# A change to a kernel

A Trainium2 kernel in raw Bass. Each change is traced through the code before it is run; then its result is given, and at the end why.

## The inputs

From the reference program:

~~~python
kernel_name = 'mk_xattn_ffn_d4_seqx_r8_0f51ea'
~~~

The reference program's inputs, by name, type and shape:

~~~text
x: float32 [32, 64, 128]
ctx_1024: float32 [32, 64, 128]
mask_BxS2_bf1: bool [32, 64]
mask_BxSxS2_bk0: bool [32, 64, 64]
L0_xattn_Wq: float32 [128, 128]
L0_xattn_bq: float32 [128]
L0_xattn_Wk: float32 [128, 128]
L0_xattn_bk: float32 [128]
L0_xattn_Wv: float32 [128, 128]
L0_xattn_bv: float32 [128]
L0_xattn_Wo: float32 [128, 128]
L0_xattn_bo: float32 [128]
L0_ffn_w1: float32 [128, 512]
L0_ffn_b1: float32 [512]
L0_ffn_w2: float32 [512, 128]
L0_ffn_b2: float32 [128]
L1_xattn_ln_gamma: float32 [128]
L1_xattn_ln_beta: float32 [128]
L1_xattn_w_q: float32 [128, 1024]
L1_xattn_w_kv: float32 [128, 2048]
L1_xattn_w_out: float32 [1024, 128]
L1_xattn_b_out: float32 [128]
L1_xattn_gate: float32 [1]
L1_ffn_router_w: float32 [128, 14]
L1_ffn_router_b: float32 [14]
L1_ffn_shared_w1: float32 [2, 128, 128]
L1_ffn_shared_b1: float32 [2, 128]
L1_ffn_shared_w2: float32 [2, 128, 128]
L1_ffn_shared_b2: float32 [2, 128]
L1_ffn_routed_w1: float32 [14, 128, 128]
L1_ffn_routed_b1: float32 [14, 128]
L1_ffn_routed_w2: float32 [14, 128, 128]
L1_ffn_routed_b2: float32 [14, 128]
L2_xattn_Wg: float32 [128, 8]
L2_xattn_bg: float32 [8]
L2_xattn_W1: float32 [8, 128, 512]
L2_xattn_b1: float32 [8, 512]
L2_xattn_W2: float32 [8, 512, 128]
L2_xattn_b2: float32 [8, 128]
L2_ffn_w_router: float32 [8, 128]
L2_ffn_w_gate: float32 [8, 352, 128]
L2_ffn_w_up: float32 [8, 352, 128]
L2_ffn_w_down: float32 [8, 128, 352]
L3_xattn_Wq: float32 [128, 128]
L3_xattn_Wk: float32 [128, 128]
L3_xattn_Wv: float32 [128, 128]
L3_xattn_Wo: float32 [128, 128]
L3_ffn_w_gate: float32 [384, 128]
L3_ffn_w_up: float32 [384, 128]
L3_ffn_w_down: float32 [128, 384]
~~~

## The kernel

This version passes the check below. Parts that the changes do not touch are left out, as marked.

~~~python
from contextlib import ExitStack
import concourse.bass as bass
from concourse import mybir
ALU = mybir.AluOpType
ACT = mybir.ActivationFunctionType
F32 = mybir.dt.float32
F32R = mybir.dt.float32r
U8 = mybir.dt.uint8
U32, I32 = mybir.dt.uint32, mybir.dt.int32
AX = mybir.AxisListType.X
P = 128
B, S, D = 32, 64, 128
TOK = B * S
NT = TOK // P
GT = 4
NG = NT // GT
# ... lines 17 to 41 left out
class Layer:
    def __init__(self):
        self.tensor = self.vector = self.scalar = self.gpsimd = self.sync = None
        self.done = None
# ... lines 46 to 51 left out
class Signal:
    def __init__(self, sem, base):
        self.sem, self.base = sem, base
# ... lines 55 to 63 left out
class Shared:
    def __init__(self, nc, ctx):
        self.nc, self.ctx, self.counted = nc, ctx, {}
    def sb(self, name, shape, dt=F32):
        return self.ctx.enter_context(self.nc.sbuf_tensor(name, shape, dt))
    def ps(self, name, shape, dt=F32):
        return self.ctx.enter_context(self.nc.psum_tensor(name, shape, dt))
    def sem(self, name):
        return self.ctx.enter_context(self.nc.semaphore(name))
    def counted_semaphore(self, name, total):
        if not total:
            return Signal(None, 0)
        name = CONTINUED.get(name, name)
        sem, base = self.counted.get(name) or (self.sem(name), 0)
        self.counted[name] = (sem, base + total)
        return Signal(sem, base)
class Norm:
    def __init__(self, sh, sb, tag, m, kind="norm"):
        self.st, self.mv = sb(f"{tag}_stats", [P, 2, 6]), sb(f"{tag}_meanvar", [P, 2, 2])
        self.ve, self.rs = sb(f"{tag}_vareps", [P, 2, 1]), sb(f"{tag}_rstd", [P, 2, 1])
        self.stats_chain = sh.counted_semaphore(f"{kind}_stats_chain", 2 * NT)
        self.var_ready = sh.counted_semaphore(f"{kind}_var_ready", NT)
        self.rstd_ready = sh.counted_semaphore(f"{kind}_rstd_ready", NT)
        self.nhalf, self.passed = m.nhalf, m.passed
    def stats(self, dve, x, t, p):
        if past(t, 2):
            dve.wait_ge(*self.rstd_ready(t - 1))
        dve.bn_stats(self.st[:, p, :], x).then_inc(self.stats_chain.sem, 1)
        dve.wait_ge(*self.stats_chain(2 * t + 1))
        apart(dve, self)
        dve.bn_aggr(self.mv[:, p, :], self.st[:, p, :]).then_inc(self.stats_chain.sem, 1)
        dve.wait_ge(*self.stats_chain(2 * t + 2))
        dve.tensor_scalar(self.ve[:, p, :], self.mv[:, p, 1:2], EPS, None, ALU.add).then_inc(self.var_ready.sem, 1)
    def rstd(self, pool, t, p, applied):
        pool.wait_ge(*self.var_ready(t + 1))
        if past(t, 2):
            pool.wait_ge(*applied(t - 1))
        pool.tensor_tensor(self.rs[:, p, :], self.ve[:, p, :], self.nhalf[:, :], ALU.pow).then_inc(self.rstd_ready.sem, 1)
    def apply(self, dve, out, x, t, p):
        dve.wait_ge(*self.rstd_ready(t + 1))
        return dve.tensor_scalar(out, x, self.mv[:, p, 0:1], self.rs[:, p, 0:1], ALU.subtract, ALU.mult)
class NormAll:
    def __init__(self, sh, m, split):
        self.seen = sh.counted_semaphore("all_stats", NT)
        self.aggregated = sh.counted_semaphore("all_aggregated", NT)
        self.var_ready = sh.counted_semaphore("all_var_ready", NG)
        self.rstd_ready = sh.counted_semaphore("all_rstd_ready", NG)
        self.xn_ready = sh.counted_semaphore("all_xn_ready", NG)
        self.xnT_ps = sh.counted_semaphore("all_xnT_in_psum", NG)
        self.xnT_ready = sh.counted_semaphore("all_xnT_ready", NG)
        self.split_ready = sh.counted_semaphore("all_xnT_split", NG if split else 0)
        self.m, self.split = m, split
        self.bank = m.banks[0]
        self.route = None
    def tile_stats(self, dve, t):
        out = self.m.stats[:, bass.ds(t, 1), :].rearrange("p o s -> p (o s)")
        dve.bn_stats(out, tile_of(self.m.X, t)).then_inc(self.seen.sem, 1)
    def stats(self, dve, g, seen=False):
        m = self.m
        ts = slice(g * GT, (g + 1) * GT)
        if not seen:
            for t in range(g * GT, (g + 1) * GT):
                self.tile_stats(dve, t)
        dve.wait_ge(*self.seen(g * GT + GT))
        for t in range(g * GT, (g + 1) * GT):
            dve.bn_aggr(m.meanvar[:, t, :], m.stats[:, t, :]).then_inc(self.aggregated.sem, 1)
        dve.wait_ge(*self.aggregated(g * GT + GT))
        dve.tensor_scalar(m.vareps[:, ts], m.meanvar[:, ts, 1], EPS, None, ALU.add).then_inc(self.var_ready.sem, 1)
    def rstd(self, pool, g):
        m = self.m
        ts = slice(g * GT, (g + 1) * GT)
        pool.wait_ge(*self.var_ready(g + 1))
        pool.tensor_tensor(m.rstd[:, ts], m.vareps[:, ts], m.nhalf[:, :].broadcast_to([P, GT]),
                           ALU.pow).then_inc(self.rstd_ready.sem, 1)
    def apply(self, dve, g):
        m = self.m
        dve.wait_ge(*self.rstd_ready(g + 1))
        for i in range(GT):
            t = g * GT + i
            ap = dve.tensor_scalar(m.xn[:, t, :], m.X[:, t, :], m.meanvar[:, t, 0:1], m.rstd[:, t:t + 1],
                                   ALU.subtract, ALU.mult)
        ap.then_inc(self.xn_ready.sem, 1)
    def turn(self, pe, g):
        pe.wait_ge(*self.xn_ready(g + 1))
        if g:
            pe.wait_ge(*self.xnT_ready(g))
        for i in range(GT):
            tr = pe.transpose(self.bank[:, i * P:(i + 1) * P], self.m.xn[:, g * GT + i, :], self.m.ident[:, :])
        tr.then_inc(self.xnT_ps.sem, 1)
    def evacuate(self, act, g):
        act.wait_ge(*self.xnT_ps(g + 1))
        cols = slice(g * GW, (g + 1) * GW)
        if self.split:
            act.activation(self.split[0][:, cols], self.bank, ACT.Copy)
        act.activation(self.m.XNT[:, cols], self.bank, ACT.Copy).then_inc(self.xnT_ready.sem, 1)
    def low_part(self, pool, g):
        pool.wait_ge(*self.xnT_ready(g + 1))
# ... lines 161 to 166 stand in the diff
    scale = float(dh) ** -0.5
    L = Layer()
# ... lines 169 to 175 stand in the diff
            xnT = sb("xnT", [P, 2, P])
        qT = sb("qT", [P, 2, P])
        kT = sb("kT", [P, 2, P])
        ctx1 = sb("ctx1", [P, 2, P])
# ... lines 180 to 190 left out
    signal = sh.counted_semaphore
    MC = RC = 2 if masked else 1
    vones = signal("vones_set", 5)
    if not early:
        xn_ready, xnT_ready, xnT_ps = signal("xn_ready", NT), signal("xnT_ready", NT), signal("xnT_in_psum", NT)
    L.norm = norm
# ... lines 197 to 207 left out
    def tensor(pe):
# ... lines 209 to 216 left out
        def turn_x(t, p):
            pe.wait_ge(*xn_ready(t + 1))
# ... lines 219 to 222 left out
            pe.transpose(J0[:, 0:P], xn[:, p, :], m.ident[:, :]).then_inc(xnT_ps.sem, 1)
# ... lines 224 to 291 left out
        def step(n, p):
            q = 1 - p
            if not early and live(n - 1):
# ... lines 295 to 306 left out
                queries(n - 1, q, not live(n))
            if live(n - 3):
                weigh_values(n - 3, q)
            if live(n - 4):
# ... lines 311 to 319 stand in the diff
            if bias is None:
                act.activation(dst, src, ACT.Copy).then_inc(done.sem, 1)
            else:
                act.activation(dst, src, ACT.Identity, bias=bias).then_inc(done.sem, 1)
        def values(t, p):
# ... lines 325 to 329 left out
            for u in range(2):
                rows = slice(u * S, (u + 1) * S)
                act.activation(vbd[rows, p, :, u::2, 0:dh], J1[rows, 0:P].rearrange("p (b c d) -> p b c d", b=2, d=dh),
                               ACT.Copy).then_inc(v_ready.sem, 1)
        def step(n, p):
            q = 1 - p
            if not early and live(n - 1):
# ... lines 337 to 352 left out
            if live(n - 4):
# ... lines 354 to 356 left out
                evac(oT[:, p, :], J2[:, 0:P], oT_ps, t + 1, oT_ready, bias["v"])
            if live(n - 1):
# ... lines 359 to 361 left out
                evac(qT[:, q, :], J0[:, 0:P], q_ps, t + 1, q_ready, bias["q"])
            if live(n - 2):
                act.wait_ge(*sub_ready(n - 1))
                pr = prob[:, p].rearrange("p h k -> p (h k)")
                act.activation(pr, pr, ACT.Exp, scale=scale).then_inc(prob_ready.sem, 1)
            if live(n - 2):
                values(n - 2, p)
# ... lines 369 to 377 stand in the diff
            for a in range(2):
                pool.wait_ge(*vones(1 + 2 * u + a))
                pool.memset(vbd[u * S:(u + 1) * S, a, :, u::2, dh:dh + 1], 1.0).then_inc(vones.sem, 1)
        pool.wait_ge(*vones(5))
        if not early:
            m.begin(pool, start)
        def step(n, p):
            if not early and live(n + 1):
                norm.rstd(pool, n + 1, 1 - p, xn_ready)
            if live(n):
# ... lines 388 to 400 left out
                if bias["o"] is not None:
                    if isinstance(t, int) and t == 0:
                        pool.wait_ge(*m.weights0)
                    pool.wait_ge(*xn_ready(t + 1))
                    xt = tile_of(m.X, t)
                    pool.tensor_tensor(xt, xt, bias["o"], ALU.add).then_inc(x_plus_bias.sem, 1)
        if not early:
# ... lines 408 to 415 stand in the diff
            if live(n - 5):
                t = n - 5
                dve.wait_ge(*out_ps(t + 1))
                if bias["o"] is not None:
                    dve.wait_ge(*x_plus_bias(t + 1))
                xt = tile_of(m.X, t)
# ... lines 422 to 455 left out
            if not early and live(n):
                if past(n, 2):
                    dve.wait_ge(*xnT_ps(n - 1))
                norm.apply(dve, xn[:, p, :], tile_of(m.X, n), n, p).then_inc(xn_ready.sem, 1)
# ... lines 460 to 468 left out
def wide_head_attention(sh, m, tag, start, w):
    nc = sh.nc
    dh = 64
    scale = float(dh) ** -0.5
    L = Layer()
    with ExitStack() as scope:
        def sb(name, shape, dt=F32):
            return scope.enter_context(nc.sbuf_tensor(f"{tag}_{name}", shape, dt))
# ... lines 477 to 479 left out
        xn = sb("xn", [P, 2, P])
# ... lines 481 to 501 left out
    signal = sh.counted_semaphore
    x1_ready, xn_ready, xnT_ready, xnT_ps = signal("x1_ready", NT), signal("xn_ready", NT), signal("xnT_ready", NT), signal("xnT_in_psum", NT)
# ... lines 504 to 513 left out
    def tensor(pe):
        m.begin(pe, start)
        pe.wait_ge(*m.dispatch.owner_ready(1))
# ... lines 517 to 539 left out
        def turn_x(t, p):
            pe.wait_ge(*xn_ready(t + 1))
# ... lines 542 to 545 left out
            pe.transpose(J0[:, 0:P], xn[:, p, :], m.ident[:, :]).then_inc(xnT_ps.sem, 1)
# ... lines 547 to 632 left out
    def scalar(act):
        m.begin(act, start)
        def step(n, p):
            q = 1 - p
            if live(n - 1):
# ... lines 638 to 641 left out
                act.activation(xnT[:, q, :], J0[:, 0:P], ACT.Identity, bias=w["beta"],
                               scale=w["gamma"]).then_inc(xnT_ready.sem, 1)
            if live(n - 3):
# ... lines 645 to 647 left out
                for half in range(2):
                    act.wait_ge(*probT_ps(2 * t + half + 1))
                    act.activation(probT[:, q, 4 * half:4 * half + 4, :].rearrange("p c q -> p (c q)"),
                                   pP[:, half, :], ACT.Copy).then_inc(probT_ready.sem, 1)
            if live(n - 1):
# ... lines 653 to 655 left out
                for j in range(2):
                    act.wait_ge(*q_ps(2 * t + j + 1))
                    act.activation(qT[:, q, 4 * j:4 * j + 4, :].rearrange("p c q -> p (c q)"), (J1, J0)[j],
                                   ACT.Copy).then_inc(q_ready.sem, 1)
            if live(n - 4):
# ... lines 661 to 663 left out
                for j in range(2):
                    act.wait_ge(*oT_ps(2 * t + j + 1))
                    act.activation(oT[:, p, 4 * j:4 * j + 4, :].rearrange("p c q -> p (c q)"), pP[:, j, :],
                                   ACT.Copy).then_inc(oT_ready.sem, 1)
            if live(n):
# ... lines 669 to 671 left out
                for j in range(2):
                    act.wait_ge(*k_ps(2 * t + j + 1))
                    act.activation(kT[:, p, 4 * j:4 * j + 4].rearrange("p c b k -> p (c b k)"), (J1, J0)[j],
                                   ACT.Copy).then_inc(k_ready.sem, 1)
            if live(n - 2):
                act.wait_ge(*sub_ready(n - 1))
                pr = prob[:, p].rearrange("p h k -> p (h k)")
                act.activation(pr, pr, ACT.Exp, scale=scale).then_inc(prob_ready.sem, 1)
# ... lines 680 to 695 left out
    def vector(dve):
        m.begin(dve, start)
        def step(n, p):
            q = 1 - p
            if live(n):
                outer.apply(dve, x1[:, p, :], tile_of(m.X, n), n, p).then_inc(x1_ready.sem, 1)
# ... lines 702 to 711 left out
            if live(n):
                if past(n, 2):
                    dve.wait_ge(*xnT_ps(n - 1))
                inner.apply(dve, xn[:, p, :], x1[:, p, :], n, p).then_inc(xn_ready.sem, 1)
# ... lines 716 to 735 left out
                dve.scalar_tensor_tensor(out=xt, in0=tmp[:, p, :], scalar=w["gate"], in1=xt, op0=ALU.mult,
                                         op1=ALU.add).then_inc(x_done.sem, 1)
# ... lines 738 to 753 left out
def experts(sh, m, tag, start, spec):
    nc = sh.nc
    E, C, gated, router, ER = spec["E"], spec["C"], spec.get("gated"), spec.get("router"), spec.get("ER", 0)
# ... lines 757 to 762 left out
        def sb(name, shape, dt=F32):
            return scope.enter_context(nc.sbuf_tensor(f"{tag}_{name}", shape, dt))
# ... lines 765 to 781 left out
    norm = NormAll(sh, m, (XH, XL))
    xn, XNT, xn_ready, xnT_ready = m.xn, m.XNT, norm.xn_ready, norm.xnT_ready
    early, after, beside = spec.get("early"), spec.get("then_norm"), spec.get("beside")
# ... lines 785 to 787 left out
    signal = sh.counted_semaphore
# ... lines 789 to 800 left out
    a_ps, s_ready, h_ready, y_ps, combined = (signal("hidden_in_psum", units * C), signal("silu_ready", units * C if gated else 0), signal("h_ready", units * C),
                                              signal("y_in_psum", units), signal("combined", units))
    L.done = combined(units)
    L.norm = norm
# ... lines 805 to 881 left out
    norm.route = route if early and router == "ctx" else None
# ... lines 883 to 993 left out
    def scalar(act):
# ... lines 995 to 1012 left out
        def one(e, p):
            if not gated:
                act.wait_ge(*w_loaded[p](loads(e, p)))
            def first(g):
                u = NG * e + g
                for c in range(C):
# ... lines 1019 to 1025 left out
                    else:
# ... lines 1027 to 1029 left out
                        act.activation(h[:, g % 2, c, :], ring[(C * g + c) % 4], spec["func"],
                                       bias=spec["b1"][:, bass.ds(e * C + c, 1)]).then_inc(h_ready.sem, 1)
# ... lines 1032 to 1036 left out
        def middle():
            if router and spec.get("b2"):
                act.wait_ge(*gT_ps(1))
                act.activation(gT[:, :, :].rearrange("p j q -> p (j q)"), J0[:, 0:E * NT // P * P],
                               ACT.Copy).then_inc(gT_ready.sem, 1)
# ... lines 1042 to 1058 left out
    def gpsimd(pool):
# ... lines 1060 to 1076 left out
        if spec.get("residual"):
            pool.wait_ge(*xn_ready(NG))
            pool.tensor_tensor(m.X[:, :, :], m.X[:, :, :], xn[:, :, :], ALU.add).then_inc(x_plus.sem, 1)
        if not router:
            pool.wait_ge(*xn_ready(NG))
# ... lines 1082 to 1092 left out
    def vector(dve):
# ... lines 1094 to 1113 left out
        dve.wait_ge(*xn_ready(NG))
# ... lines 1115 to 1156 left out
        def one(e, p):
# ... lines 1158 to 1169 left out
            def second(e, p, g):
                u = NG * e + g
                dve.wait_ge(*y_ps(u + 1))
                if has(e, 1):
                    dve.wait_ge(*combined(u - NG + 1))
                if not router:
                    xg = m.X[:, g * GT:(g + 1) * GT, :].rearrange("p t d -> p (t d)")
                    dve.tensor_tensor(xg, xg, y_bank(e, g), ALU.add).then_inc(combined.sem, 1)
                    return
                for i in range(GT):
                    t = g * GT + i
                    st = dve.scalar_tensor_tensor(out=m.X[:, t, :], in0=y_bank(e, g)[:, i * P:(i + 1) * P],
                                                  scalar=gates[:, t, bass.ds(e, 1)], in1=m.X[:, t, :],
                                                  op0=ALU.mult, op1=ALU.add)
                st.then_inc(combined.sem, 1)
            def next_norm(g):
                dve.wait_ge(*combined(NG * e + g + 1))
# ... lines 1187 to 1200 left out
        def middle():
            if router and spec.get("b2"):
                dve.wait_ge(*combined(NG * (E - 2) - 1))
# ... lines 1204 to 1211 left out
class Dispatch:
    def __init__(self, sh, m, tag, E, like=None):
        self.m, self.E = m, E
        signal = sh.counted_semaphore
        if like is None:
            sb = sh.sb
            self.logits, self.first, self.second, self.work, self.at = (
                sb(f"route_{k}", [P, NT, E]) for k in ("logits", "first", "second", "work", "at"))
            self.both, self.upto, self.ahead = (sb(f"route_{k}", [P, E, NT]) for k in ("both", "upto", "ahead"))
            self.best, self.rowmax, self.gate = sb("route_best", [P, 2, NT]), sb("route_rowmax", [P, NT]), sb("route_gate", [P, 2, NT])
            self.ntile, self.mine = sb("route_ntile", [P, 3, E]), sb("route_mine", [P, 2, NT, E])
            self.slot, self.lane = sb("route_slot", [P, 2 * NT]), sb("route_lane", [P, 2 * NT])
            self.block = sb("route_block", [P, 2, 2 * NT])
            self.owner, self.part = sb("route_owner", [P, NB]), sb("route_part", [P, 3, NB])
            self.token_of, self.place_of = sb("route_token_of", [P, NB], U32), sb("route_place_of", [P, NB], U32)
            self.before, self.expert_f = sb("route_before", [1, NTILE, E]), sb("route_expert_f", [1, NTILE])
            self.expert = sb("route_expert", [1, NTILE], I32)
            self.blk = sb("route_is_block", [P, CH, NB])
            self.A, self.Bm = sb("route_A", [P, 2, CH, NB], F32R), sb("route_B", [P, 2, CH, P], F32R)
        else:
            self.logits, self.first, self.second, self.work, self.at = (
                like.logits, like.first, like.second, like.work, like.at)
            self.both, self.upto, self.ahead = like.both, like.upto, like.ahead
            self.best, self.rowmax, self.gate, self.ntile, self.mine = like.best, like.rowmax, like.gate, like.ntile, like.mine
            self.slot, self.lane, self.block, self.owner, self.part = like.slot, like.lane, like.block, like.owner, like.part
            self.token_of, self.place_of, self.before = like.token_of, like.place_of, like.before
            self.expert_f, self.expert, self.blk, self.A, self.Bm = like.expert_f, like.expert, like.blk, like.A, like.Bm
        self.lg_ps, self.lg_read = signal("route_logits_in_psum", NG), signal("route_logits_read", 1)
        self.chain = signal(f"{tag}_chain", 100)
        self.links = 0
        self.both_ready, self.ranks_ps = signal("route_both_ready", 1), signal("route_ranks_in_psum", 1)
        self.ab_ready, self.ab_used = signal("route_ab_ready", NCH), signal("route_ab_used", NCH)
        self.owner_ready, self.token_ready, self.place_ready = signal("route_owner_ready", 1), signal("route_token_ready", 1), signal("route_place_ready", 1)
        self.expert_ready = signal("route_expert_ready", 1)
        self.exp_in, self.exp_out, self.gate_ready = signal("route_exp_in", 1), signal("route_exp_out", 1), signal("route_gate_ready", 1)
# ... lines 1247 to 1257 left out
        E, m, link, work = self.E, self.m, self.link, self.work
# ... lines 1259 to 1286 left out
    def gate_exps(self, act):
        act.wait_ge(*self.exp_in(1))
        act.activation(self.gate[:, 1, :], self.gate[:, 1, :], ACT.Exp).then_inc(self.exp_out.sem, 1)
    def gates(self, dve):
# ... lines 1291 to 1293 left out
        dve.tensor_tensor(self.gate[:, 1, :], self.gate[:, 1, :], self.gate[:, 0, :], ALU.mult
                          ).then_inc(self.gate_ready.sem, 1)
    def rank_products(self, pe, bank):
        E = self.E
# ... lines 1298 to 1305 left out
        E, link = self.E, self.link
# ... lines 1307 to 1325 left out
        E = self.E
# ... lines 1327 to 1354 left out
    def table(self, act, bank):
        act.wait_ge(*self.ab_used(NCH))
        act.activation(self.owner[:, :], bank[:, 0:NB], ACT.Copy).then_inc(self.owner_ready.sem, 1)
# ... lines 1358 to 1368 left out
class NormRows(NormAll):
    def __init__(self, sh, m):
        self.seen = sh.counted_semaphore("all_stats", NT)
        self.aggregated = sh.counted_semaphore("all_aggregated", NT)
        self.var_ready = sh.counted_semaphore("all_var_ready", NG)
        self.rstd_ready = sh.counted_semaphore("all_rstd_ready", NG)
        self.xn_ready = sh.counted_semaphore("all_xn_ready", NG)
        self.m, self.route = m, None
    def turn(self, pe, g):
        pass
class TurnedWeights:
    def __init__(self, sh, sb, E, C):
        self.first, self.last = sb("E3_first", [P, E, 2 * C * P]), sb("E3_last", [P, E, C, D])
        self.E, self.C = E, C
        self.zeroed = sh.counted_semaphore("E3_raw_zeroed", 1)
        self.raw_here = [sh.counted_semaphore(f"routed_raw_here{k}", 80 * (E // 2)) for k in range(2)]
        self.in_psum, self.ready = sh.counted_semaphore("routed_w_turned_in_psum", 3 * E), sh.counted_semaphore("routed_w_turned", 3 * E)
# ... lines 1386 to 1409 left out
    def keep(self, act, q):
# ... lines 1411 to 1414 left out
        act.activation(dst, self.bank[:, 0:n], ACT.Copy).then_inc(self.ready.sem, 1)
def dispatched_experts(sh, m, tag, start, spec):
    nc = sh.nc
    E, C, gated, disp = spec["E"], spec["C"], spec.get("gated"), spec["dispatch"]
    W1, W2, back, turns = spec["w1"], spec["w2"], spec["back"], spec.get("turns")
    L = Layer()
    with ExitStack() as scope:
        def sb(name, shape, dt=F32):
            return scope.enter_context(nc.sbuf_tensor(f"{tag}_{name}", shape, dt))
        xg, XT = sb("rows", [P, 4, D]), sb("XT", [P, 2, TILE])
        h, y = sb("h", [P, 2, C, TILE]), sb("y", [P, 3, D])
        WE = sb("weights", [P, 2, W1.shape[2]])
        if gated:
# ... lines 1428 to 1434 stand in the diff
    signal = sh.counted_semaphore
    def uses(n, k):
        return (NTILE + n - 1 - k) // n
    rows_stored = signal("routed_rows_stored", 16 * NG)
    x_here = [signal(f"routed_rows_here{k}", 16 * uses(4, k)) for k in range(4)]
    xT_ps, xT_ready = signal("routed_rows_turned", NTILE), signal("routed_rows_split", NTILE)
    a_ps, h_ready, s_ready = signal("routed_hidden_in_psum", (2 if gated else 1) * NTILE), signal("routed_hidden", NTILE), signal("routed_silu", NTILE if gated else 0)
    w_ready = signal("routed_weights_ready", NTILE)
# ... lines 1443 to 1449 stand in the diff
    def turned_at(n):
        return n - 2 if turns and 0 <= n - 2 < 3 * turns.E else None
    def sync(sp):
        for g in range(NG):
            sp.wait_ge(*xn_ready(g + 1))
            sp.dma_start(rows[g * GW:(g + 1) * GW, :].rearrange("(t p) d -> p t d", p=P),
                         m.xn[:, g * GT:(g + 1) * GT, :]).then_inc(rows_stored.sem, 16)
# ... lines 1457 to 1462 left out
        for g in range(NG):
            for k in range(2):
                at = k * TOK + g * GW
# ... lines 1466 to 1473 stand in the diff
                pe.wait_ge(*norm.xnT_ready(g + 1))
                disp.logit_products(pe, J1, m.XNT, spec["wr"], g)
            disp.rank_products(pe, J1)
            for j in range(NCH):
                disp.table_products(pe, J1, j)
            pe.wait_ge(*disp.owner_ready(1))
        m.begin(pe, start)
        pe.wait_ge(*disp.expert_ready(1))
# ... lines 1482 to 1505 left out
        def second(i):
            p = i % 2
            e = pe.value_load(disp.expert[0:1, i:i + 1], min_val=0, max_val=E - 1)
# ... lines 1509 to 1517 left out
        for i in range(NTILE):
            first(i)
            if i + 1 < NTILE:
                turn(i + 1)
            if i >= 1:
                second(i - 1)
# ... lines 1524 to 1538 stand in the diff
        def rows_turned(i):
            act.wait_ge(*xT_ps(i + 1))
            if i >= 2:
                act.wait_ge(*a_ps(2 * i - 2))
            act.activation(XT[:, i % 2, :], T[i % 2][:, 0:P], ACT.Copy).then_inc(xT_ready.sem, 1)
        def weights(i):
            e = act.value_load(disp.expert[0:1, i:i + 1], min_val=0, max_val=E - 1)
            if i >= 2:
                act.wait_ge(*a_ps(2 * i - 2))
            act.activation(WE[:, i % 2, :], W1[:, bass.ds(e, 1), :].rearrange("p o f -> p (o f)"), ACT.Copy).then_inc(w_ready.sem, 1)
# ... lines 1549 to 1555 left out
        def hidden(i):
            p = i % 2
            e = act.value_load(disp.expert[0:1, i:i + 1], min_val=0, max_val=E - 1)
# ... lines 1559 to 1561 left out
            for c in range(C):
                ac = act.activation(h[:, p, c, :], m.banks[2 + i % 3][:, c * P:(c + 1) * P], spec["func"],
                                    bias=spec["b1"][:, bass.ds(e * C + c, 1)])
            ac.then_inc(h_ready.sem, 1)
        if gated:
# ... lines 1567 to 1574 left out
                    rows_turned(i + 1)
            disp.gate_exps(act)
        else:
            for i in range(NTILE):
# ... lines 1579 to 1587 stand in the diff
        pool.wait_ge(*disp.token_ready(1))
        pool.wait_ge(*rows_stored(16 * NG))
        def fetch(i):
            if i >= 4:
                pool.wait_ge(*xT_ps(i - 3))
            pool.indirect_dma_start(out=xg[:, i % 4, :], out_offset=None, in_=rows[:, :],
                                    in_offset=bass.IndirectOffsetOnAxis(ap=disp.token_of[:, i:i + 1], axis=0)
                                    ).then_inc(x_here[i % 4].sem, 16)
        def send(i):
            pool.wait_ge(*y_out(i + 1))
            if i == 0:
                pool.wait_ge(*disp.place_ready(1))
            pool.indirect_dma_start(out=yrows[:, :], in_=y[:, i % 3, :], in_offset=None,
                                    out_offset=bass.IndirectOffsetOnAxis(ap=disp.place_of[:, i:i + 1], axis=0)
                                    ).then_inc(y_sent[i % 3].sem, 16)
        for i in range(3):
            fetch(i)
        for i in range(NTILE + 2):
            if i + 3 < NTILE:
# ... lines 1607 to 1614 stand in the diff
            disp.experts_of_tiles(dve)
            for j in range(NCH):
                disp.places(dve, j)
            disp.indices(dve)
        m.begin(dve, start)
        dve.wait_ge(*disp.expert_ready(1))
# ... lines 1621 to 1625 left out
        def weights(i):
            e = dve.value_load(disp.expert[0:1, i:i + 1], min_val=0, max_val=E - 1)
# ... lines 1628 to 1639 left out
        def output(i):
# ... lines 1641 to 1647 left out
            else:
                dve.tensor_tensor(y[:, i % 3, :], Y[i % 2][:, 0:P],
                                  spec["b2all"][:, bass.ds(e, 1), :].rearrange("p o d -> p (o d)"), ALU.add
# ... lines 1651 to 1655 left out
        for i in range(NTILE):
# ... lines 1657 to 1663 left out
            if "prepare" in spec and i >= 4:
                spec["prepare"](dve, i - 4)
        output(NTILE - 1)
        disp.gates(dve)
        dve.wait_ge(*disp.gate_ready(1))
# ... lines 1669 to 1687 stand in the diff
    nc = sh.nc
    C = 3
    K = C * NG
    QMAX = 32767.0
    L = Layer()
    with ExitStack() as scope:
        def sb(name, shape, dt=F32):
            return scope.enter_context(nc.sbuf_tensor(f"{tag}_{name}", shape, dt))
        G, U, SG = (sb(name, [P, K, GW]) for name in ("gate", "up", "sig"))
        am = sb("amax", [P, 5, 2 * K])
        a1, b1 = sb("amax_rows", [P, 5]), sb("amax_all", [P, 5])
        scale, inv = sb("scale", [P, 5]), sb("inv", [P, 5])
        by_gated = sb("gated_scale_by_qmax", [P, 1])
    J0, J1 = m.banks[0], m.banks[1]
    norm = NormAll(sh, m, None)
    xn, XNT, xn_ready, xnT_ready = m.xn, m.XNT, norm.xn_ready, norm.xnT_ready
    signal = sh.counted_semaphore
# ... lines 1705 to 1730 left out
    def tensor(pe):
        m.begin(pe, start)
        for g in range(NG):
            norm.turn(pe, g)
        pe.wait_ge(*xnT_ready(NG))
        def spread_max(r):
            pe.wait_ge(*rows_max(r + 1))
            pe.transpose(J0[0:1, 0:P], a1[:, r:r + 1], m.ident[:, :]).then_inc(turned.sem, 1)
            pe.wait_ge(*one_max(r + 1))
            pe.matmul(J1[:, 0:1], m.ones[0:1, :], b1[0:1, r:r + 1], start=True, stop=True).then_inc(spread_ps.sem, 1)
        spread_max(X_)
        def gate_up(g):
            pe.wait_ge(*x_q(g + 1))
            for j in range(2 * C):
                if not isinstance(g, int) or g >= 1:
                    pe.wait_ge(*gu_here(2 * C * g - 2 * C + j + 1))
                pe.matmul(m.banks[2 + j], w["gu"][:, j * P:(j + 1) * P], columns(XNT, g, GW), start=True,
                          stop=True).then_inc(gu_ps.sem, 1)
        gate_up(0)
        with pe.Fori(1, NG) as g:
            gate_up(g)
        for r in (G_, U_, S_, O_):
            spread_max(r)
        for g in range(NG):
            for c in range(C):
                pe.wait_ge(*o_q(C * g + c + 1))
                if c == 0 and g >= 2:
                    pe.wait_ge(*x_done(g - 1))
                for i in range(GT):
                    mm = pe.matmul(m.banks[2 + g % 2][:, i * P:(i + 1) * P], G[:, C * g + c, i * P:(i + 1) * P],
                                   w["d"][:, c * P:(c + 1) * P], start=(c == 0 and i == 0), stop=(c == C - 1),
                                   skip_group_check=True)
            mm.then_inc(y_ps.sem, 1)
    def scalar(act):
        m.begin(act, start)
        for g in range(NG):
            norm.evacuate(act, g)
        def gate_up(g):
            for j in range(2 * C):
                act.wait_ge(*gu_ps(2 * C * g + j + 1))
                apart(act, m)
                act.activation(piece((G, U)[j // C], C * g + j % C), m.banks[2 + j], ACT.Copy).then_inc(gu_here.sem, 1)
        with act.Fori(0, NG) as g:
            gate_up(g)
        def scaled(x, r, done):
            act.activation(x, x, ACT.Identity, bias=m.round[:, 0:1], scale=inv[:, r:r + 1]).then_inc(done.sem, 1)
        act.wait_ge(*inv_set(G_ + 1))
        act.wait_ge(*gu_here(2 * K))
        def gate_pass(n):
            if on(n):
                scaled(piece(G, n), G_, g_a)
            if on(n - 1):
                act.wait_ge(*g_q(n))
                apart(act, m)
                act.activation(piece(SG, n - 1), piece(G, n - 1), ACT.Sigmoid).then_inc(sig.sem, 1)
            if on(n - 2):
                act.wait_ge(*sig(n - 1))
                apart(act, m)
                act.activation(piece(SG, n - 2), piece(SG, n - 2), ACT.Identity, bias=m.round[:, 0:1],
                               scale=65536.0).then_inc(sig_a.sem, 1)
        passes(act, gate_pass, K, 2)
        act.wait_ge(*inv_set(S_ + 1))
        with act.Fori(0, K) as k:
            scaled(piece(G, k), S_, gs_a)
        act.wait_ge(*o_inv(1))
        with act.Fori(0, K) as k:
            scaled(piece(G, k), O_, o_a)
# ... lines 1798 to 1812 left out
    def vector(dve):
# ... lines 1814 to 1819 left out
        dve.wait_ge(*xn_ready(NG))
        dve.tensor_reduce(am[:, X_, 0:1], xn[:, :, :].rearrange("p t d -> p (t d)"), AX, ALU.max,
                          apply_absolute_value=True).then_inc(xmax.sem, 1)
        def find_scale(r, src, seen, count, by=1.0 / QMAX):
# ... lines 1824 to 1826 left out
            dve.tensor_reduce(b1[0:1, r:r + 1], J0[0:1, 0:P], AX, ALU.max).then_inc(one_max.sem, 1)
            dve.wait_ge(*spread_ps(r + 1))
            dve.tensor_scalar(scale[:, r:r + 1], J1[:, 0:1], by, 1e-12, ALU.mult, ALU.max).then_inc(scale_set.sem, 1)
            dve.wait_ge(*scale_set(r + 1))
            dve.reciprocal(inv[:, r:r + 1], scale[:, r:r + 1]).then_inc(inv_set.sem, 1)
# ... lines 1832 to 1874 left out
        dve.tensor_scalar(by_gated[:, :], scale[:, S_:S_ + 1], 1.0 / QMAX, None, ALU.mult).then_inc(by_gated_set.sem, 1)
# ... lines 1876 to 1890 left out
        dve.tensor_tensor(inv[:, O_:O_ + 1], inv[:, O_:O_ + 1], scale[:, S_:S_ + 1], ALU.mult).then_inc(o_inv.sem, 1)
# ... lines 1892 to 1900 left out
def late_preparation(sh, m, ins, load):
    C, NB = 3, 12
# ... lines 1903 to 1946 left out
    def tensor(pe):
        for k in range(4):
            tr = pe.transpose(m.banks[0][:, k * P:(k + 1) * P], w3_raw[:, k, :], m.ident[:, :])
        tr.then_inc(turned_ps, 1)
        pe.wait_ge(chain, 7)
        for k in range(3):
            if k >= 1:
                pe.wait_ge(turned, k)
            for c in range(C):
                tr = pe.transpose(m.banks[1 - k % 2][:, c * P:(c + 1) * P], q[:, k, c * P:(c + 1) * P], m.ident[:, :])
            tr.then_inc(turned_ps, 1)
        pe.wait_ge(turned, 4)
    def scalar(act):
        act.wait_ge(turned_ps, 1)
        act.activation(w3[:, :, :].rearrange("p k f -> p (k f)"), m.banks[0], ACT.Copy).then_inc(turned, 1)
        for k in range(3):
            act.wait_ge(turned_ps, k + 2)
            dst = d[:, :] if k == 2 else gu[:, k * C * P:(k + 1) * C * P]
            act.activation(dst, m.banks[1 - k % 2][:, 0:C * P], ACT.Copy).then_inc(turned, 1)
# ... lines 1966 to 1968 left out
def build(nc, ins, out, which=tuple(range(8))):
    ctx = ExitStack()
    with ctx:
        sh = Shared(nc, ctx)
        sb, sem = sh.sb, sh.sem
        class M:
            pass
        m = M()
        m.X = sb("X", [P, NT, D])
        m.ctxT = sb("ctxT", [P, TOK])
        m.xn = sb("xn", [P, NT, P])
# ... lines 1980 to 1985 stand in the diff
        hmask16 = sb("hmask16", [P, H])
        m.maskbias = sb("maskbias", [P, NT, S])
        m.rowvalid = sb("rowvalid", [P, NT])
        ctx_raw = m.xn
# ... lines 1990 to 2038 left out
        gate_raw, gate = spread("L1gate_raw", ins["L1_xattn_gate"]), sb("L1gate", [P, 1])
        w1["gate"] = gate[:, 0:1]
        gate_ready = sem("gate_ready")
        b2 = {}
        for name, E, parts in (("L1", 16, [("L1_ffn_routed_b2", 14), ("L1_ffn_shared_b2", 2)]),):
# ... lines 2044 to 2052 left out
        wr3 = columns_of(ins["L2_ffn_w_router"])
        b2all = sb("E2b2all", [P, 8, D])
# ... lines 2055 to 2060 left out
        b1_2 = columns_of(ins["L2_xattn_b1"].rearrange("e (c p) -> (e c) p", p=P))
# ... lines 2062 to 2076 left out
        late, qw, masks_set = late_preparation(sh, m, ins, load)
        NLOAD = 16 * len(loads)
# ... lines 2079 to 2084 left out
        m.dispatch = Dispatch(sh, m, "E2", 8)
        m.dispatch3 = Dispatch(sh, m, "E3", 8, like=m.dispatch)
# ... lines 2087 to 2090 left out
        e2_here = sh.counted_semaphore("E2_weights_here", 16 * 9)
# ... lines 2092 to 2101 left out
        m.norm_after, m.stats_after = {}, {}
        start0 = [(x_first_loaded, 16), (consts, 23), (turned, NG + 1)]
        makers = {
            0: lambda st: small_head_attention(sh, m, "A0", st, w0, b0, False),
            2: lambda st: wide_head_attention(sh, m, "A1", st + [(gate_ready, 1)], w1),
        }
        makers[1] = lambda st: experts(sh, m, "F0", st, dict(
            seen=0 in which, beside=m.dispatch, beside_wr=wr2, beside_br=br2, E=1, C=4, func=ACT.Gelu, bo=f0b2,
            weights=lambda e: (ins["L0_ffn_w1"].rearrange("(o d) f -> o d f", o=1),
                               ins["L0_ffn_w2"].rearrange("(o d) f -> o d f", o=1),
                               e), b1=b1_0))
        def weights1(e):
            if isinstance(e, int) and e >= 14:
                return ins["L1_ffn_shared_w1"], ins["L1_ffn_shared_w2"], e - 14
            return ins["L1_ffn_routed_w1"], ins["L1_ffn_routed_w2"], e
        makers[3] = lambda st: experts(sh, m, "E1", st, dict(
            then_norm=4 in which, seen=2 in which,
# ... lines 2119 to 2129 stand in the diff
        early_stats = {0: "A0", 2: "A1"}
        early_norm = {3: "E1", 4: "E2", 5: "E3"}
        layers, st = [], start0
        if which[0] != 0:
# ... lines 2134 to 2136 left out
            st = st + [(loaded, NLOAD), (turned, NG + 2)]
        for k in which:
            if k == 4:
                m.turns = TurnedWeights(sh, shared_by_both, 8, 3)
                m.back = shared_by_both("routed_back", [P, 2, NT, D])
            layers.append(makers[k](st))
            if k == 5:
                routed.close()
            if k - 1 in early_norm and k - 1 in which:
                m.norm_after[early_norm[k - 1]] = layers[-1].norm
            if k - 1 in early_stats and k - 1 in which:
                m.stats_after[early_stats[k - 1]] = layers[-1].norm
            st = [layers[-1].done]
# ... lines 2150 to 2155 left out
        def _(sp):
            ctx_rows, x_rows = (ins[k].rearrange("(t u) s d -> (u s) t d", u=2) for k in ("ctx_1024", "x"))
            for g in range(NG):
                ts = slice(g * GT, (g + 1) * GT)
                sp.dma_start(ctx_raw[:, ts, :], ctx_rows[:, ts, :]).then_inc(ctx_loaded[g], 16)
            sp.dma_start(m.X[:, 0:GT, :], x_rows[:, 0:GT, :]).then_inc(x_first_loaded, 16)
            sp.dma_start(m.X[:, GT:NT, :], x_rows[:, GT:NT, :]).then_inc(x_loaded, 16)
# ... lines 2163 to 2170 left out
            for g in range(NG):
                ts = slice(g * GT, (g + 1) * GT)
                sp.wait_ge(final[0], final[1] - NG + 1 + g)
                sp.dma_start(out_rows[:, ts, :], m.X[:, ts, :]).then_inc(stored, 16)
# ... lines 2175 to 2240 left out
        def _(act):
# ... lines 2242 to 2245 left out
            for g in range(NG):
                act.wait_ge(turned_ps, g + 1)
                act.activation(m.ctxT[:, g * GW:(g + 1) * GW], m.banks[g % 2], ACT.Copy).then_inc(turned, 1)
            act.wait_ge(turned_ps, NG + 1)
            act.activation(cols0[:, :], m.banks[2][:, 0:3], ACT.Copy).then_inc(turned, 1)
            layers[0].scalar(act)
            act.wait_ge(loaded, NLOAD)
            act.activation(gate[:, :], gate_raw, ACT.Tanh).then_inc(gate_ready, 1)
            act.wait_ge(turned_ps, NG + 2)
            act.activation(cols[:, 0:row[0]], m.banks[2][:, 0:row[0]], ACT.Copy).then_inc(turned, 1)
# ... lines 2256 to 2277 left out
def kernel(**inputs):
# ... lines 2279 to 2283 left out
    for name in _INS:
        a = np.ascontiguousarray(inputs[name])
        arrays[f"in_{name}"] = a
        ins[name] = nc.dram_tensor(f"in_{name}", a.shape, mybir.dt.from_np(a.dtype), kind="ExternalInput").ap()
# ... lines 2288 to 2291 left out
~~~

## The check

Each version is built for the chip and then run in the instruction-level simulator with its race detector on. The run must end, and the outputs must be finite and agree with the reference within bounds. A version can fail by a data race, a semaphore race, a deadlock, NaN or inf, wrong values, a read of memory that it has not written, or a refusal by the build. The simulator fills memory that was never written with NaN and refuses most reads of bytes that still belong to an earlier tile.

## Change 1, to the kernel above

~~~diff
--- before.py
+++ after.py
@@ -161,6 +161,29 @@
         cols = slice(g * GW, (g + 1) * GW)
         hi, lo = self.split
         pool.tensor_tensor(lo[:, cols], self.m.XNT[:, cols], hi[:, cols], ALU.subtract).then_inc(self.split_ready.sem, 1)
+class NormSpread(NormAll):
+    def __init__(self, sh, m):
+        super().__init__(sh, m, None)
+        self.minus_mean_ready = sh.counted_semaphore("all_minus_mean", NG)
+        self.shift_ready = sh.counted_semaphore("all_shift", NG)
+    def moments(self, dve, g):
+        m = self.m
+        ts = slice(g * GT, (g + 1) * GT)
+        self.stats(dve, g)
+        dve.tensor_scalar(m.minus_mean[:, ts], m.meanvar[:, ts, 0], -1.0, None, ALU.mult).then_inc(self.minus_mean_ready.sem, 1)
+    def shift(self, pool, g):
+        m = self.m
+        ts = slice(g * GT, (g + 1) * GT)
+        self.rstd(pool, g)
+        pool.wait_ge(*self.rstd_ready(g + 1))
+        pool.wait_ge(*self.minus_mean_ready(g + 1))
+        pool.tensor_tensor(m.shift[:, ts], m.minus_mean[:, ts], m.rstd[:, ts], ALU.mult).then_inc(self.shift_ready.sem, 1)
+    def apply_by_scalar(self, act, g):
+        m = self.m
+        act.wait_ge(*self.shift_ready(g + 1))
+        for t in range(g * GT, (g + 1) * GT):
+            ap = act.activation(m.xn[:, t, :], m.X[:, t, :], ACT.Identity, bias=m.shift[:, t:t + 1], scale=m.rstd[:, t:t + 1])
+        ap.then_inc(self.xn_ready.sem, 1)
 def small_head_attention(sh, m, tag, start, w, bias, masked, early=False):
     nc = sh.nc
     dh = D // H
@@ -169,7 +192,7 @@
     with ExitStack() as scope:
         def sb(name, shape, dt=F32):
             return scope.enter_context(nc.sbuf_tensor(f"{tag}_{name}", shape, dt))
-        norm = NormAll(sh, m, None) if early else Norm(sh, sb, f"{tag}_ln", m)
+        norm = NormSpread(sh, m) if early else Norm(sh, sb, f"{tag}_ln", m)
         if not early:
             xn = sb("xn", [P, 2, P])
         if not early:
@@ -311,9 +334,6 @@
                 project(n - 4, p)
         pipeline(pe, step, LO, HI, END)
     def scalar(act):
-        if early:
-            for g in range(NG):
-                norm.evacuate(act, g)
         m.begin(act, start)
         def evac(dst, src, ready, n, done, bias=None):
             act.wait_ge(*ready(n))
@@ -369,9 +389,6 @@
         pipeline(act, step, LO, HI, END)
     def gpsimd(pool):
         if early:
-            for g in range(NG):
-                norm.rstd(pool, g)
-        if early:
             m.begin(pool, start)
         pool.memset(vbd[:, :, :, :, :].rearrange("p a b h d -> p (a b h d)"), 0.0).then_inc(vones.sem, 1)
         for u in range(2):
@@ -408,8 +425,6 @@
             norm.rstd(pool, 0, 0, xn_ready)
         pipeline(pool, step, LO, HI, END)
     def vector(dve):
-        if early:
-            norm.apply(dve, NG - 1)
         m.begin(dve, start)
         def step(n, p):
             q = 1 - p
@@ -1428,7 +1443,7 @@
             sg = sb("sg", [P, 2, C, TILE])
         if turns:
             turns.begin(sb("raw", [P, 2, 3, 3 * P]), spec["turn_from"], m.banks[5], m.ident[:, :])
-    norm = NormAll(sh, m, None) if gated else NormRows(sh, m)
+    norm = NormSpread(sh, m) if gated else NormRows(sh, m)
     xn_ready = norm.xn_ready
     T, Y, J1 = m.banks[0:2], m.banks[6:8], m.banks[1]
     rows, yrows = m.rows_dram, m.y_dram
@@ -1443,7 +1458,7 @@
     y_ps, y_out = signal("routed_y_in_psum", NTILE), signal("routed_y", NTILE)
     y_sent = [signal(f"routed_y_sent{k}", 16 * uses(3, k)) for k in range(3)]
     y_here = [signal(f"routed_y_here{g}", 32) for g in range(NG)]
-    taken, combined = signal("routed_first_taken", NT), signal("routed_combined", NG)
+    weighed, added, combined = signal("routed_second_weighed", NG), signal("routed_second_added", NG), signal("routed_combined", NG)
     L.done = combined(NG)
     L.norm = norm
     m.split_free, m.weights_here = [], []
@@ -1466,8 +1481,6 @@
                 sp.dma_start(back[:, k, g * GT:(g + 1) * GT, :],
                              yrows[at:at + GW, :].rearrange("(t p) d -> p t d", p=P)).then_inc(y_here[g].sem, 16)
     def tensor(pe):
-        if spec.get("late"):
-            spec["late"].tensor(pe)
         if gated:
             for g in range(NG):
                 norm.turn(pe, g)
@@ -1524,15 +1537,13 @@
             if turned_at(i) is not None:
                 turns.turn(pe, turned_at(i))
         second(NTILE - 1)
+        if spec.get("late"):
+            spec["late"].tensor(pe)
         if spec.get("then_attention"):
             for g in range(2):
                 m.norm_after[tag].turn(pe, g)
     def scalar(act):
-        if spec.get("late"):
-            spec["late"].scalar(act)
         if gated:
-            for g in range(NG):
-                norm.evacuate(act, g)
             disp.table(act, J1)
         m.begin(act, start)
         act.wait_ge(*disp.expert_ready(1))
@@ -1579,9 +1590,24 @@
                 hidden(i)
                 if turned_at(i) is not None:
                     turns.keep(act, turned_at(i))
+        if spec.get("late"):
+            spec["late"].scalar(act)
+        act.wait_ge(*disp.gate_ready(1))
+        after = m.norm_after[tag]
+        for g in range(NG + 2):
+            if g < NG:
+                act.wait_ge(*y_here[g](32))
+                for t in range(g * GT, (g + 1) * GT):
+                    ac = act.activation(back[:, 1, t, :], back[:, 1, t, :], ACT.Copy, scale=disp.gate[:, 1, t:t + 1])
+                ac.then_inc(weighed.sem, 1)
+            if 0 <= g - 2:
+                after.evacuate(act, g - 2)
+            if 0 <= g - 1 < NG:
+                after.apply_by_scalar(act, g - 1)
     def gpsimd(pool):
-        for g in range(NG):
-            norm.rstd(pool, g)
+        if not gated:
+            for g in range(NG):
+                norm.rstd(pool, g)
         m.begin(pool, start)
         if turns:
             turns.zero(pool)
@@ -1607,8 +1633,17 @@
                 fetch(i + 3)
             if i >= 2:
                 send(i - 2)
+        after = m.norm_after[tag]
+        for g in range(NG + 1):
+            if g < NG:
+                ts = slice(g * GT, (g + 1) * GT)
+                pool.wait_ge(*weighed(g + 1))
+                pool.tensor_tensor(m.X[:, ts, :], m.X[:, ts, :], back[:, 1, ts, :], ALU.add).then_inc(added.sem, 1)
+            if g:
+                after.shift(pool, g - 1)
     def vector(dve):
-        norm.apply(dve, NG - 1)
+        if not gated:
+            norm.apply(dve, NG - 1)
         if gated:
             disp.choose(dve, J1, None)
             disp.slots(dve, J1)
@@ -1669,19 +1704,13 @@
         after = m.norm_after[tag]
         for g in range(NG):
             dve.wait_ge(*y_here[g](32))
-            for k in range(2):
-                if k:
-                    dve.wait_ge(*taken(g * GT + GT))
-                for t in range(g * GT, (g + 1) * GT):
-                    st = dve.scalar_tensor_tensor(out=m.X[:, t, :], in0=back[:, k, t, :], scalar=disp.gate[:, k, t:t + 1],
-                                                  in1=m.X[:, t, :], op0=ALU.mult, op1=ALU.add)
-                    if k == 0:
-                        st.then_inc(taken.sem, 1)
+            dve.wait_ge(*added(g + 1))
+            for t in range(g * GT, (g + 1) * GT):
+                st = dve.scalar_tensor_tensor(out=m.X[:, t, :], in0=back[:, 0, t, :], scalar=disp.gate[:, 0, t:t + 1],
+                                              in1=m.X[:, t, :], op0=ALU.mult, op1=ALU.add)
             st.then_inc(combined.sem, 1)
             dve.wait_ge(*combined(g + 1))
-            after.stats(dve, g)
-            if g:
-                after.apply(dve, g - 1)
+            after.moments(dve, g)
     L.tensor, L.scalar, L.gpsimd, L.vector, L.sync = tensor, scalar, gpsimd, vector, sync
     return L
 def quantised_ffn(sh, m, tag, start, w):
@@ -1980,6 +2009,7 @@
         m.XNT = sb("XNT", [P, TOK])
         m.stats, m.meanvar = sb("stats", [P, NT, 6]), sb("meanvar", [P, NT, 2])
         m.vareps, m.rstd = sb("vareps", [P, NT]), sb("rstd", [P, NT])
+        m.minus_mean, m.shift = sb("minus_mean", [P, NT]), sb("shift", [P, NT])
         m.ident = sb("ident", [P, P])
         m.nhalf = sb("nhalf", [P, 1])
         m.hmask = sb("hmask", [P, HP])
@@ -2119,11 +2149,11 @@
             E=16, C=1, func=ACT.Gelu, router="x", ER=14, loads_beside=(load_first_parts, load_last_parts), wr=wr1, br=br1, whole=True, residual=True, b2=True,
             b2rep=b2["L1"], tmask=tmask16, b1=b1_1, weights=weights1))
         makers[4] = lambda st: dispatched_experts(sh, m, "E2", st, dict(
-            E=8, C=4, func=ACT.Relu, dispatch=m.dispatch, prepare=late.vector, b1=b1_2, b2all=b2all,
+            E=8, C=4, func=ACT.Relu, dispatch=m.dispatch, late=late, prepare=late.vector, b1=b1_2, b2all=b2all,
             w1=e2_first, w2=e2_last, weights_here=e2_here(16 * 9), back=m.back, turns=m.turns,
             turn_from=(ins["L2_ffn_w_gate"], ins["L2_ffn_w_up"], ins["L2_ffn_w_down"])))
         makers[5] = lambda st: dispatched_experts(sh, m, "E3", st, dict(
-            E=8, C=3, gated=True, dispatch=m.dispatch3, late=late, wr=wr3, then_attention=6 in which,
+            E=8, C=3, gated=True, dispatch=m.dispatch3, wr=wr3, then_attention=6 in which,
             w1=m.turns.first, w2=m.turns.last, weights_here=m.turns.ready(3 * 8), back=m.back))
         makers[6] = lambda st: small_head_attention(sh, m, "A3", st + [masks_set, late.done], w3, dict.fromkeys("qkvo"), True, early=5 in which)
         makers[7] = lambda st: quantised_ffn(sh, m, "Q3", st + [late.done], qw)
~~~

### Trace

1. Hunks, in order.
- New class `NormSpread`: semaphores `all_minus_mean` and `all_shift`; methods `moments` (DVE), `shift` (pool), `apply_by_scalar` (ACT).
- `small_head_attention`: the early norm becomes `NormSpread`; its ACT `evacuate`, pool `rstd` and DVE `apply(NG - 1)` go.
- `dispatched_experts`: the gated norm becomes `NormSpread`; `taken` is replaced by `weighed` and `added`, NG each.
- PE and ACT: `late` moves from the start of E3 to the end of E2.
- ACT tail: in-place weighting of `back[:, 1]`, then `evacuate` and `apply_by_scalar` of the next norm.
- Pool tail: X += back[:, 1], then `shift`. `rstd` at the start only if not gated.
- DVE: `apply(NG - 1)` only if not gated; the tail adds only k=0 and calls `moments`.
- `build`: `m.minus_mean` and `m.shift`, [P, 16] each; `late` moves from E3's spec to E2's.

2. Constants: TOK = 2048, NT = 16, GT = 4, NG = 4. The growth is 128 bytes a partition. Named semaphores grow by three (four new, `routed_first_taken` gone). The total cannot be formed from the printed lines.

3. Does each removed block have a replacement? For E3's norm, the object is `m.norm_after["E2"]`, because `early_norm` maps 4 to "E2" and k=5 stores `layers[-1].norm`. For A3's norm it is `m.norm_after["E3"]`. Both are `NormSpread`. Per norm, `xn_ready` gets four increments (one `ap.then_inc` per group), `xnT_ready` four, `rstd_ready` four, `var_ready` four. E2's own `NormRows` still has pool `rstd` and DVE `apply(NG - 1)` under `if not gated`, with its earlier groups in E1's `next_norm`. The totals agree with the counted sizes.

4. ACT tail by hand, `range(NG + 2)` = 0..5. g=0: weigh 0. g=1: weigh 1, apply 0. g=2: weigh 2, evacuate 0, apply 1. g=3: weigh 3, evacuate 1, apply 2. g=4: evacuate 2, apply 3. g=5: evacuate 3; `0 <= 4 < NG` is false, so no apply. Is there a cycle with the pool? Pool: add 0; add 1, shift 0; add 2, shift 1; add 3, shift 2; shift 3. Apply 0 needs shift 0, behind add 1, which needs `weighed(2)`, issued before apply 0. Apply 2 needs shift 2, behind add 3, which needs weigh 3, at the head of the same ACT trip. No cycle there.

5. DVE against the pool: DVE group g waits `added(g + 1)`, then combines and runs `moments`. Shift g waits `var_ready(g + 1)` and `minus_mean_ready(g + 1)`, both from `moments` g. DVE waits for nothing from shift. For g=3: added(4), combined(4), moments 3, shift 3, apply 3. That closes.

6. PE against ACT: `turn(g)` waits `xn_ready(g + 1)` and, for g above 0, `xnT_ready(g)`. Turn 1 needs apply 1 and evacuate 0, both in ACT trip 2 in the right order. For E3, PE reaches these turns at the head of E3's `tensor`, before its printed `m.begin`. For A3, turns 0 and 1 stand at E3's end; those for 2 and 3 lie in lines left out. Suppose they wait for E3's done, `combined(4)`: that depends on weigh 3, in ACT trip 3, before evacuate 2 blocks in trip 4. No cycle appears on either placement.

7. Does moving `late` reorder anything? On PE the code after E2's `second(NTILE - 1)` was E3's head, beginning with `late.tensor`; E2 has no `then_attention`. So PE order is the same. On ACT, `late.scalar` likewise follows E2's loop directly, as at the old head of E3. `late.tensor` ends with `pe.wait_ge(turned, 4)`, so banks 0 and 1 have been read before `turn(0)` writes bank 0. `chain` 7 comes from `late.vector`, run in E2's DVE loop, which does not pass through the new ACT tail.

8. Can ACT read `gate[:, 1]` early? `act.wait_ge(*disp.gate_ready(1))` follows the multiplication that finishes that row. For E3, ACT issues `gate_exps` before this wait. For E2 the old DVE code already had to pass `gate_ready` without any ACT instruction beyond this point, so the wait is met. May E3's `choose` overwrite the shared gate while ACT reads it? DVE waited `added(4)`, behind `weighed(4)`, attached to the last ACT read. Ordered.

9. `back`: sp puts both halves on `y_here[g]`, 16 each, and ACT and DVE both wait 32. ACT rewrites only half 1, DVE reads only half 0, and the pool reads half 1 after `weighed`. E3's refill waits behind E3's sends, which the pool issues only after waiting `y_out`, raised by DVE after its waits on `added` for the E2 adds; the DVE reads of E2 precede E3's routing.

10. `m.X`: the pool adds to group g after E1's done through `m.begin(pool,start)`; DVE writes it after `added`; ACT reads it after `shift_ready`, which is behind `combined`. While ACT reads group g-1, the pool and DVE touch later groups. A3's DVE output additions wait `out_ps`, produced behind XNT and so behind ACT's evacuations.

11. Do new names have writers first? `minus_mean` is written in `moments`, after `aggregated` was waited for inside `stats`, so the DVE read of `meanvar` is fenced. `m.rstd` is read by the pool only after `rstd_ready(g + 1)`. The Trainium skill's GPSIMD page says consecutive Pool instructions are no barrier between cores; this wait orders the two instructions here. `m.shift` is read after `shift_ready`; `rstd` precedes it through that pool wait.

12. Reuse at E3's end: the pool overwrites `rstd` and `shift`, last read by ACT at E2's end. The pool first waits `weighed` of E3, a later ACT instruction. DVE overwrites `minus_mean` after `added`, likewise later. `m.xn` is overwritten at E2's end after row storage: the pool waited `rows_stored(16 * NG)` before fetching, and the products of the fetched rows reach ACT through PE's `a_ps`. At E3's end PE turns and row stores precede by the same chain. XNT's logit readers precede the tokens of E3.

13. A semaphore race on `all_xn_ready`, now raised by DVE in some layers and ACT in others? E2's last DVE increment precedes DVE's `var_ready` for E3, which the pool and then ACT wait for. E3-end ACT increments precede Q3's DVE increments through the whole of A3. The sets never overlap.

14. Legality: `ACT.Identity` with AP bias and AP scale occurs already (`bias=w["beta"]`, `scale=w["gamma"]`). Copy with a [P, 1] AP scale is new. The ScalarE page gives scale as an immediate or a per-partition pointer, and the tables page mentions Copy's own operand handling without detail, so a small doubt stays. Pool operands are all SBUF fp32, of equal shape [P, 4, 128] or [P, 4].

15. Values: x·rstd + (−mean·rstd) equals (x − mean)·rstd up to rounding, and X + g1·y1 + g0·y0 only changes the addition order. A near tie in E3's router could flip, which is unlikely.

16. Nothing found fails. The riskiest new access is ACT's apply reading X, rstd and shift written by DVE and the pool, and `act.wait_ge(*self.shift_ready(g + 1))` closes it. What remains is the unformed semaphore total and Copy with an AP scale. The forecast is a pass.

Verdict before the run: it passes the check (chance of passing: 84 in 100).

### Result

The version passed the check. It also gave the right result on a Trainium2 chip.

## Why change 1 passed

A near version deadlocked:

~~~text
DeadlockException: Deadlock detected!
simulate(): machine quiescent with 56 timeline(s) still parked — deadlock:
  core 0 I-11272: parked on SemWait { wait: SyncWait { sync_type: semaphore, id: 173, ant_name: Some("all_shift"), wait_mode: sem_ge_imm, wait_value: Some(9), wait_reg: None }, receive_overhead_ns: 8 }
  core 0 I-15804: parked on SemWait { wait: SyncWait { sync_type: semaphore, id: 224, ant_name: Some("routed_second_added"), wait_mode: sem_ge_imm, wait_value: Some(3), wait_reg: None }, receive_overhead_ns: 7 }
[cut]
~~~

From that version to this one (the hunks that bear on the fault; one other is left out):

~~~diff
--- before.py
+++ after.py
@@ -110,6 +110,4 @@
         self.rstd_ready = sh.counted_semaphore("all_rstd_ready", NG)
         self.xn_ready = sh.counted_semaphore("all_xn_ready", NG)
-        self.minus_mean_ready = sh.counted_semaphore("all_minus_mean", NG)
-        self.shift_ready = sh.counted_semaphore("all_shift", NG)
         self.xnT_ps = sh.counted_semaphore("all_xnT_in_psum", NG)
         self.xnT_ready = sh.counted_semaphore("all_xnT_ready", NG)
@@ -146,4 +144,27 @@
                                    ALU.subtract, ALU.mult)
         ap.then_inc(self.xn_ready.sem, 1)
+    def turn(self, pe, g):
+        pe.wait_ge(*self.xn_ready(g + 1))
+        if g:
+            pe.wait_ge(*self.xnT_ready(g))
+        for i in range(GT):
+            tr = pe.transpose(self.bank[:, i * P:(i + 1) * P], self.m.xn[:, g * GT + i, :], self.m.ident[:, :])
+        tr.then_inc(self.xnT_ps.sem, 1)
+    def evacuate(self, act, g):
+        act.wait_ge(*self.xnT_ps(g + 1))
+        cols = slice(g * GW, (g + 1) * GW)
+        if self.split:
+            act.activation(self.split[0][:, cols], self.bank, ACT.Copy)
+        act.activation(self.m.XNT[:, cols], self.bank, ACT.Copy).then_inc(self.xnT_ready.sem, 1)
+    def low_part(self, pool, g):
+        pool.wait_ge(*self.xnT_ready(g + 1))
+        cols = slice(g * GW, (g + 1) * GW)
+        hi, lo = self.split
+        pool.tensor_tensor(lo[:, cols], self.m.XNT[:, cols], hi[:, cols], ALU.subtract).then_inc(self.split_ready.sem, 1)
+class NormSpread(NormAll):
+    def __init__(self, sh, m):
+        super().__init__(sh, m, None)
+        self.minus_mean_ready = sh.counted_semaphore("all_minus_mean", NG)
+        self.shift_ready = sh.counted_semaphore("all_shift", NG)
     def moments(self, dve, g):
         m = self.m
@@ -190,5 +193,5 @@
         def sb(name, shape, dt=F32):
             return scope.enter_context(nc.sbuf_tensor(f"{tag}_{name}", shape, dt))
-        norm = NormAll(sh, m, None) if early else Norm(sh, sb, f"{tag}_ln", m)
+        norm = NormSpread(sh, m) if early else Norm(sh, sb, f"{tag}_ln", m)
         if not early:
             xn = sb("xn", [P, 2, P])
@@ -1441,5 +1444,5 @@
         if turns:
             turns.begin(sb("raw", [P, 2, 3, 3 * P]), spec["turn_from"], m.banks[5], m.ident[:, :])
-    norm = NormAll(sh, m, None) if gated else NormRows(sh, m)
+    norm = NormSpread(sh, m) if gated else NormRows(sh, m)
     xn_ready = norm.xn_ready
     T, Y, J1 = m.banks[0:2], m.banks[6:8], m.banks[1]
~~~

`counted_semaphore` reserves when it is called: `self.counted[name] = (sem, base + total)`. Every reserved total that a later holder builds on must therefore be incremented in full, or each later holder's base lies above the count that the earlier holders' increments reach, and its last waits cannot be met by its own increments. That rule comes from the code.

`minus_mean_ready` and `shift_ready` are incremented only in `moments` and `shift`, which only the norms of E3 and A3 go through. In this version only `NormSpread.__init__` reserves them, and `NormSpread` is used exactly where `gated` or `early` holds. E3 gets base 0 and A3 base 4.

In the near version `NormAll.__init__` reserved both, so the norms of F0 and E1 took 4 each and never paid. `NormRows` does not call that constructor. E3's base became 8, and `act.wait_ge(*self.shift_ready(g + 1))` at g=0 asked for 8 + 1 = 9, as the message prints for `all_shift`.

The pool did add 0 and add 1, then likely parked in `shift` of group 0 on `all_minus_mean`, also reserved from base 8; the two printed lines do not show that wait. `routed_second_added` then stayed at 2, and the other parked line, waiting for 3, is DVE's `dve.wait_ge(*added(g + 1))` at g=2.

The trace in hindsight. The interleaving was decided by step 4 (weigh, evacuate, apply against add, shift) and step 5 (DVE never waits for a shift); both recount correctly.

The gap is the base. Step 3 matched totals for `xn_ready`, `xnT_ready`, `rstd_ready` and `var_ready`, but not for the two new semaphores, and never asked which other norms reserve them. Step 16 named the data order of the apply as the riskiest access instead.

Step 3's "earlier groups in E1's `next_norm`", step 6's turns 2 and 3, and step 9's refill rested on left-out lines. The result settles step 2's semaphore total and step 14's Copy with a [P, 1] scale.

To carry over. When a change adds a counted semaphore whose constructor call reserves a total and moves the base, list every object that runs that constructor and check that each one performs all the increments it reserves.
